# A change to a kernel

A Trainium2 kernel in raw Bass. Each change is traced through the code before it is run; then its result is given, and at the end why.

## The inputs

From the reference program:

~~~python
kernel_name = 'mk_recurrent_d4_jaxref_r8_427dd6'
~~~

The reference program's inputs, by name, type and shape:

~~~text
L0_attn_x: float32 [32, 256, 128]
L0_attn_Wq: float32 [128, 128]
L0_attn_bq: float32 [128]
L0_attn_Wk: float32 [128, 128]
L0_attn_bk: float32 [128]
L0_attn_Wv: float32 [128, 128]
L0_attn_bv: float32 [128]
L0_attn_Wbeta: float32 [128, 16]
L0_attn_bbeta: float32 [16]
L0_attn_Wo: float32 [128, 128]
L0_attn_bo: float32 [128]
L0_ffn_fast_b: float32 [16, 16]
L0_ffn_w_fc: float32 [512, 128]
L0_ffn_w_proj: float32 [128, 512]
L0_ffn_u: float32 [512, 16]
L0_ffn_v: float32 [16, 128]
L0_ffn_gate: float32 []
L1_attn_w_in: float32 [128, 128]
L1_attn_w_out: float32 [128, 128]
L1_attn_w_gate: float32 [128, 128]
L1_attn_b_gate: float32 [128]
L1_attn_log_decay: float32 [64]
L1_attn_frequency: float32 [64]
L1_attn_coupling: float32 [4, 16, 16]
L1_attn_w_mlp1: float32 [512, 128]
L1_attn_b_mlp1: float32 [512]
L1_attn_w_mlp2: float32 [128, 512]
L1_attn_b_mlp2: float32 [128]
L1_attn_ln1_g: float32 [128]
L1_attn_ln1_b: float32 [128]
L1_attn_ln2_g: float32 [128]
L1_attn_ln2_b: float32 [128]
L1_ffn_router_w: float32 [128, 8]
L1_ffn_w1: float32 [8, 128, 512]
L1_ffn_w2: float32 [8, 512, 128]
L1_ffn_bias: float32 [1, 1, 128]
L2_attn_ln1_g: float32 [128]
L2_attn_ln1_b: float32 [128]
L2_attn_in_proj_w: float32 [128, 512]
L2_attn_conv_w: float32 [256, 1, 4]
L2_attn_conv_b: float32 [256]
L2_attn_x_proj_w: float32 [256, 32]
L2_attn_dt_proj_w: float32 [16, 256]
L2_attn_dt_proj_b: float32 [256]
L2_attn_A_log: float32 [256, 16]
L2_attn_D_skip: float32 [256]
L2_attn_out_proj_w: float32 [256, 128]
L2_attn_ln2_g: float32 [128]
L2_attn_ln2_b: float32 [128]
L2_attn_q_w: float32 [128, 128]
L2_attn_k_w: float32 [128, 32]
L2_attn_v_w: float32 [128, 32]
L2_attn_o_w: float32 [128, 128]
L2_attn_ln3_g: float32 [128]
L2_attn_ln3_b: float32 [128]
L2_attn_w1: float32 [128, 512]
L2_attn_w2: float32 [512, 128]
L2_attn_w3: float32 [128, 512]
L2_ffn_W_proj: float32 [128, 128]
L2_ffn_b_proj: float32 [128]
L2_ffn_W_gate: float32 [128, 8]
L2_ffn_W1: float32 [8, 128, 512]
L2_ffn_b1: float32 [8, 512]
L2_ffn_ln1_g: float32 [8, 512]
L2_ffn_ln1_b: float32 [8, 512]
L2_ffn_W2: float32 [8, 512, 128]
L2_ffn_b2: float32 [8, 128]
L2_ffn_ln_g: float32 [128]
L2_ffn_ln_b: float32 [128]
L3_attn_in_proj_w: float32 [512, 128]
L3_attn_in_proj_b: float32 [512]
L3_attn_conv_w: float32 [256, 4]
L3_attn_conv_b: float32 [256]
L3_attn_A_log: float32 [16, 256]
L3_attn_D: float32 [256]
L3_attn_x_proj_w: float32 [96, 256]
L3_attn_dt_proj_w: float32 [256, 64]
L3_attn_dt_proj_b: float32 [256]
L3_attn_out_proj_w: float32 [128, 256]
L3_attn_out_proj_b: float32 [128]
L3_ffn_w_up: float32 [512, 128]
L3_ffn_w_down: float32 [128, 512]
~~~

## The kernel

This version passes the check below. Parts that the changes do not touch are left out, as marked.

~~~python
from contextlib import ExitStack, contextmanager
import concourse.bass as bass
from concourse import mybir
F32 = mybir.dt.float32
BF16 = mybir.dt.bfloat16
ALU = mybir.AluOpType
ACT = mybir.ActivationFunctionType
AX = mybir.AxisListType.X
P = 128
B, T = 32, 256
N = B * T
TILE = 512
# ... lines 13 to 16 left out
def phase(nc, names, inside=None):
    stage = nc.next_id()
    sems = [nc.alloc_semaphore(f"{n}_{stage}") for n in names.split()]
    if inside is not None:
        block, held = inside
        held.extend(sems)
        yield (block, *sems)
        return
    with nc.Block() as block:
        yield (block, *sems)
    nc.clear_and_free_semaphores(sems)
    nc.all_engine_barrier()
# ... lines 29 to 44 left out
def layernorm(nc, tag, src, dst, const, gain=None, shift=None, keep=None, inside=None, after=None, down=False):
    Q = 4
    C = 32
    with ExitStack() as ctx:
# ... lines 49 to 57 left out
        def at(n):
# ... lines 59 to 69 left out
        def _(pe):
            def centre(g):
                for n in range(g * Q, (g + 1) * Q):
                    if n >= 3:
                        pe.wait_ge(copied, n - 2)
                    nc.tensor.matmul(cen[:, n % 3], const["centre"], src[:, tile(at(n))], start=True, stop=True).then_inc(centred, 1)
# ... lines 76 to 89 left out
                    nc.tensor.matmul(spread[:, j], const["first"][j * C:(j + 1) * C], ri[j * C:(j + 1) * C, g % 2],
                                     start=True, stop=True).then_inc(spread_ready, 1)
# ... lines 92 to 172 left out
def weights(nc, groups, name, w, inside=None):
    src, cols = groups[name]
    with nc.sbuf_tensor(f"w_{name}_{nc.next_id()}", [P, src.shape[1]], F32) as sb:
# ... lines 176 to 185 left out
def delta_ffn(nc, w, wfc_t, wproj_t, xn, x_in, x_out, x_slots):
    HH = HL // 2
    PAIRS = STEPS // 2
    NP = NT * PAIRS
    HALF = 2 * HH * D0
    M = 4
    with ExitStack() as ctx:
        def sb(name, shape):
            return ctx.enter_context(nc.sbuf_tensor("d_" + name, shape, F32))
# ... lines 195 to 205 left out
        kb = sb("kb", [P, 2, PAIRS, 2, HALF])
# ... lines 207 to 230 left out
        HS = HH * D0 * D0
        def slot(a, n):
# ... lines 233 to 238 left out
        def _(sp):
            for i in range(NT):
# ... lines 241 to 245 left out
                if 2 <= i < 2 + CLEARS:
                    sp.dma_start(rows_out[i - 2], zeros[:].unsqueeze(1).broadcast_to([P, 4, TILE])).then_inc(cleared, 16)
            sp.wait_ge(cleared, CLEARS * 16)
        @block.tensor
        def _(pe):
            def project(a):
                for n, name in enumerate(("Wq", "Wk", "Wv", "Wbeta")):
# ... lines 253 to 256 left out
                    nc.tensor.matmul(ring[:, slot(a, n)], w[name], xn[:, tile(a)], start=True, stop=True).then_inc(projected, 1)
# ... lines 258 to 294 left out
        def _(act):
# ... lines 296 to 323 left out
            def lift(a):
                act.wait_ge(prepared, a * 2 + 1)
                nc.scalar.activation(kb_up[:, a % 2], kb[:, a % 2], ACT.Copy).then_inc(lifted, 1)
# ... lines 327 to 342 left out
        def _(pool):
# ... lines 344 to 353 left out
            def values(a):
                if not a:
                    pool.wait_ge(turned, 1)
                for f in range(2):
                    G.tensor_tensor(vb[:, a % 2, :, f], by_step(tm[:, a % 2, 2], f), beta(a, f), ALU.mult).then_inc(parts, 1)
            def keys(a):
# ... lines 360 to 364 left out
                for f in range(2):
                    pool.wait_ge(parts, a * 6 + 3 + f)
                    G.tensor_tensor(kb[:, a % 2, :, f], k2[:, a % 2, :, f], beta(a, f), ALU.mult).then_inc(parts, 1)
                pool.wait_ge(parts, a * 6 + 6)
                first, second = (ap[:, a % 2].rearrange("p n f c -> p (n f) c") for ap in (k2, kb))
                G.tensor_tensor(cross[:].rearrange("p nh d -> p (nh d)"), first[:, :, 0:HH * D0], second[:, :, HH * D0:],
                                ALU.mult).then_inc(m_ready, 1)
            def correct(a):
                pool.wait_ge(c_ready, a + 1)
# ... lines 374 to 380 left out
            def queries(i, p):
# ... lines 382 to 386 left out
                G.tensor_tensor(sq_q[:, 2 * p:2 * p + 2], state[:, n % 3],
                                qt.unsqueeze(2).broadcast_to([P, 2 * HL, D0, D0]), ALU.mult).then_inc(sq_ready, 1)
# ... lines 389 to 418 left out
        def _(dve):
# ... lines 420 to 425 left out
            def norms(a):
                dve.wait_ge(sqk_ready, a + 1)
                V.tensor_reduce(nrm[:], sqk[:], AX, ALU.add).then_inc(norm2, 1)
# ... lines 429 to 433 left out
            def overlaps(a):
                dve.wait_ge(m_ready, a + 1)
                V.tensor_reduce(c[:], cross[:], AX, ALU.add).then_inc(c_ready, 1)
            def outputs(i, j):
                dve.wait_ge(sq_ready, i * PAIRS + 2 * j + 2)
                V.tensor_reduce(o_tm[:, j * P:(j + 1) * P], sq_q[:, 4 * j:4 * j + 4].rearrange("p t h e -> p (t h) e"),
                                AX, ALU.add).then_inc(o_part, 1)
# ... lines 441 to 445 left out
            def pair(i, p):
                n = i * PAIRS + p
                old, one, two = state[:, (n + 2) % 3, 1], state[:, n % 3, 0], state[:, n % 3, 1]
                at = [slice(f * HS, (f + 1) * HS) for f in range(2)]
                for f in range(2):
                    dve.wait_ge(state_ready, 2 * n + f + 1)
                    V.tensor_tensor(prod[:, f], old[:, at[f]].unsqueeze(1).broadcast_to([P, 2, HS]),
                                    kb_up[:, i % 2, p, f].rearrange("p (sh e) -> p sh e", e=D0).unsqueeze(2)
                                    .broadcast_to([P, 2 * HH, D0, D0]), ALU.mult).then_inc(stepped, 1)
                for f in range(2):
                    dve.wait_ge(stepped, n * 10 + f + 1)
                    V.tensor_reduce(pred[:, f], prod[:, f], AX, ALU.add).then_inc(stepped, 1)
# ... lines 458 to 460 left out
                for f in range(2):
                    dve.wait_ge(stepped, n * 10 + f + 5)
                    V.tensor_tensor(outer[:, f], upd[:, f].unsqueeze(2).broadcast_to([P, HALF, D0]),
                                    k2[:, i % 2, p, f].rearrange("p (sh e) -> p sh e", e=D0).unsqueeze(2)
                                    .broadcast_to([P, 2 * HH, D0, D0]), ALU.mult).then_inc(stepped, 1)
                if n >= 3:
                    dve.wait_ge(sq_ready, n - 2)
                for f in range(2):
                    dve.wait_ge(stepped, n * 10 + f + 7)
                    V.tensor_tensor(one[:, at[f]], old[:, at[f]], outer[:, f, 0:HS], ALU.add).then_inc(stepped, 1)
                for f in range(2):
                    dve.wait_ge(stepped, n * 10 + f + 9)
                    V.tensor_tensor(two[:, at[f]], one[:, at[f]], outer[:, f, HS:], ALU.add).then_inc(state_ready, 1)
# ... lines 474 to 501 left out
        def sb(name, shape):
            return ctx.enter_context(nc.sbuf_tensor(name, shape, F32))
# ... lines 504 to 552 left out
LAG = 3
# ... lines 554 to 561 left out
class Marks:
    def __init__(self, eng, sem, start=0):
        self.eng, self.sem, self.start, self.n, self.at = eng, sem, start, 0, {}
# ... lines 565 to 567 left out
        self.at[name] = self.n
    def need(self, name):
        self.eng.wait_ge(self.sem, self.start + self.at[name])
# ... lines 571 to 574 left out
def eigen_tables(nc, w, cos_t, sin_t, decay, wa, wb, inside, after):
    with ExitStack() as ctx:
        def sb(name, shape):
            return ctx.enter_context(nc.sbuf_tensor(name, shape, F32))
        ph, tn, hs = sb("et_ph", [P, CH]), sb("et_tn", [P, CH]), sb("et_hs", [P, CH])
        mag = sb("et_mag", [P, 1])
        ps = ctx.enter_context(nc.psum_tensor("et_ps", [P, 2, P], F32))
# ... lines 582 to 618 left out
def eigen_mixer(nc, w, xnn, xn, x1, cos_t, sin_t, decay, wa, wb, inside, after):
    G = 2
    with ExitStack() as ctx:
        def sb(name, shape):
            return ctx.enter_context(nc.sbuf_tensor(name, shape, F32))
# ... lines 624 to 659 left out
        def _(dve):
            dve.sem_inc(beta_used, G)
            dve.sem_inc(done, G)
            with dve.Fori(0, NT // G) as i:
# ... lines 664 to 690 left out
                for j in range(G):
                    m.need(("g", j))
                    at = tile(i * G + j)
                    nc.vector.tensor_tensor(x1[:, at], gate[:, j], xn[:, at], ALU.add).then_inc(done, 1)
E8 = 8
NBLK = N // P
def clear_rows(nc, x_slots):
    with ExitStack() as ctx:
# ... lines 699 to 705 left out
        def _(sp):
            sp.wait_ge(zeroed, 1)
            for i in range(rows_out.shape[0]):
                sp.dma_start(rows_out[i], zeros[:].unsqueeze(1).broadcast_to([P, 4, TILE])).then_inc(cleared, 16)
            sp.wait_ge(cleared, rows_out.shape[0] * 16)
def route(nc, tag, w, router, x_in, tok, topk, capacity, slots, x_slots, counts, inside, weight=None, free=None, x_ready=None):
# ... lines 712 to 714 left out
    with ExitStack() as ctx:
        def sb(name, shape, dt=F32):
            return ctx.enter_context(nc.sbuf_tensor(tag + name, shape, dt))
        ps = ctx.enter_context(nc.psum_tensor(tag + "_ps", [P, R, TILE], F32))
        ps_l = ps[:, 2:6].rearrange("p g (b e) -> p (g b) e", e=32)[:, :, 0:E8]
        ps_c, ps_t = (counts[:, n].rearrange("p (b e) -> p b e", e=E8) for n in range(2))
# ... lines 721 to 723 left out
        mask = sb("mask", [P, NBLK, E8])
        run = sb("run", [P, NBLK, E8])
        tot = sb("tot", [P, NBLK, E8])
        mx = sb("mx", [P, NBLK])
# ... lines 728 to 737 left out
        def _(pe):
            def turn_logits(g):
                pe.wait_ge(moved, g + 1)
                at = ps[:, 2 + g].rearrange("p (j c e) -> p j c e", j=4, e=32)
# ... lines 742 to 755 left out
            def count(k):
# ... lines 757 to 759 left out
                nc.tensor.matmul(counts[:, 1], w["ones"], flat, start=True, stop=True).then_inc(counted, 1)
# ... lines 761 to 793 left out
        def _(pool):
            for k in range(topk):
                pool.wait_ge(placed, k + 1)
                for b in range(NBLK):
                    if k == 0:
                        pool.wait_ge(copied, b // 4 + 1)
                    at = slots[:, k * NBLK + b:k * NBLK + b + 1]
# ... lines 801 to 825 left out
                    ch.then(V.tensor_tensor_scan(run[:, :, e], w["ones"][:, 0:NBLK], tot[:, :, e], 0.0,
                                                 ALU.mult, ALU.add))
# ... lines 828 to 851 left out
        def sb(name, shape, dt=F32):
            return ctx.enter_context(nc.sbuf_tensor("xg_" + name, shape, dt))
# ... lines 854 to 942 left out
def gather_rows(nc, slots, y_slots, tok0, tok1, inside):
    names = " ".join(f"fetched{n}" for n in range(NBLK // 4))
    with phase(nc, names, inside) as (block, *fetched):
        last_slot = y_slots.shape[0] - 1
        @block.gpsimd
        def _(pool):
            for b in range(NBLK):
                for k, tok in enumerate((tok0, tok1)):
                    at = slots[:, k * NBLK + b:k * NBLK + b + 1]
# ... lines 952 to 1051 left out
def layer1(nc, w0, groups, x, xn, x_d, x_slots, y_slots):
    def rows_of(ap):
        return ap.rearrange("p (b c) -> p b c", c=P)
    with ExitStack() as ctx:
        def sb(name, shape, dt=F32):
            return ctx.enter_context(nc.sbuf_tensor("l1_" + name, shape, dt))
# ... lines 1058 to 1061 left out
        with ExitStack() as experts:
# ... lines 1063 to 1067 left out
            with joint(nc) as stage, ExitStack() as mixer:
                def mx(name, shape):
                    return mixer.enter_context(nc.sbuf_tensor("l1_" + name, shape, F32))[:]
                tables = mx("cos", [P, CH]), mx("sin", [P, CH]), mx("decay", [P, TILE]), mx("wa", [P, P]), mx("wb", [P, P])
                with nc.psum_tensor("r1_counts", [P, 2, TILE], F32) as counts:
# ... lines 1073 to 1086 left out
PAD = TAPS - 1
# ... lines 1088 to 1092 left out
UNITS = 2 * GROUPS
# ... lines 1094 to 1121 left out
    def sb(name, shape):
        return ctx.enter_context(nc.sbuf_tensor(("m3_" if l3 else "m2_") + name, shape, F32))
    return (sb("wconv", [P, TAPS, DI]), sb("a_neg", [P, 2 * NSTATE]), None,
            sb("diag_d", [P, 2, P]), sb("conv_bias", [P, 2]), sb("corr", [P, 2, PAD]))
def mamba(nc, w, parts, l3, hp, res, out, bc_d, gate_of=None):
    wconv, a_neg, diag_y, diag_d, conv_bias, corr = parts
    with ExitStack() as ctx:
        def sb(name, shape, dt=F32):
            return ctx.enter_context(nc.sbuf_tensor(("m3_" if l3 else "m2_") + name, shape, dt))
        ps_h = ctx.enter_context(nc.psum_tensor(f"mb{3 if l3 else 2}_h", [P, 2, SG, TILE], F32))
        ps_y = ctx.enter_context(nc.psum_tensor(f"mb{3 if l3 else 2}_y", [P, 2, TILE], F32))
        ps_w = ctx.enter_context(nc.psum_tensor(f"mb{3 if l3 else 2}_w", [P, 2, TILE], F32))
# ... lines 1134 to 1165 left out
        NU = NT * UNITS
        by_pool = [q % (2 if l3 else 4) == 0 for q in range(NU)]
        pool_units = [sum(by_pool[:q]) for q in range(NU + 1)]
        dve_units = [q - pool_units[q] for q in range(NU + 1)]
# ... lines 1170 to 1172 left out
        def _(pe):
# ... lines 1174 to 1180 left out
            def gate(a, h):
                pe.wait_ge(dt_taken, 2 * a + 1 + h)
                if h == out_bank and a >= 2:
                    pe.wait_ge(x_done, a - 1)
# ... lines 1185 to 1201 left out
            def sum_states(q):
# ... lines 1203 to 1205 left out
                else:
                    pe.wait_ge(hc_ready, dve_units[q + 1])
# ... lines 1208 to 1211 left out
            def project_out(i):
                pe.wait_ge(yg_ready, 2 * i + 2)
                pe.wait_ge(dt_taken, 2 * min(i + 2, NT))
                if i == NT - 1:
                    pe.wait_ge(sg_ready, 2 * NT)
                    pe.wait_ge(x_done, i)
# ... lines 1218 to 1220 left out
                mm.then_inc(out_ready, 1)
# ... lines 1222 to 1255 left out
        def _(act):
# ... lines 1257 to 1283 left out
            def step_exp(a, h):
                act.wait_ge(abs_ready, 2 * a + h + 1)
                nc.scalar.activation(sp[:, h], sp[:, h], ACT.Exp, scale=-1.0).then_inc(exp_ready, 1)
            def step_log(a, h):
                act.wait_ge(exp_ready, 2 * a + h + 1)
# ... lines 1289 to 1318 left out
            def decay(q):
# ... lines 1320 to 1323 left out
                if q >= 2 and not by_pool[q - 2]:
                    act.wait_ge(hc_ready, dve_units[q - 1])
# ... lines 1326 to 1339 left out
        def _(sync):
# ... lines 1341 to 1348 left out
            for i in range(NT):
                sync.wait_ge(bcf_ready if l3 else low_ready, i + 1)
                if i >= 2:
                    sync.wait_ge(hc_ready, dve_units[(i - 1) * UNITS])
# ... lines 1353 to 1357 left out
                for g in range(GROUPS):
# ... lines 1359 to 1362 left out
                    for at, dst, done in ((g * SG, bsb, b_in), (NSTATE + g * SG, csb, c_in)):
# ... lines 1364 to 1366 left out
                        if n >= RING and dst is csb:
                            sync.wait_ge(hc_ready, dve_units[free])
# ... lines 1369 to 1379 left out
        def _(pool):
# ... lines 1381 to 1400 left out
            def gate_old(a):
                pool.wait_ge(x_done, a + 1)
# ... lines 1403 to 1430 left out
        def _(dve):
# ... lines 1432 to 1434 left out
            def fix(a, h):
                dve.wait_ge(xs_in, 2 * a + 1 + h)
                at = rows(ps_w[:, h])[:, :, 0:PAD]
                V.tensor_tensor(at, at, corr[:, h].unsqueeze(1).broadcast_to([P, RT, PAD]), ALU.add).then_inc(xs_fixed, 1)
# ... lines 1439 to 1464 left out
            def gated(i):
                if i:
                    dve.wait_ge(out_ready, i)
# ... lines 1468 to 1471 left out
            def finish(i):
                dve.wait_ge(out_ready, i + 1)
                if l3:
                    if i >= 2:
                        dve.wait_ge(sent[i % 2], i // 2 * 16)
                    V.tensor_scalar(so[:, i % 2], ps_w[:, out_bank], w["out_b"], None, ALU.add).then_inc(x_done, 1)
                else:
                    V.tensor_tensor(out[:, tile(i)], ps_w[:, out_bank], res[:, tile(i)], ALU.add).then_inc(x_done, 1)
# ... lines 1480 to 1499 left out
NH, NKV, DH = 16, 4, 8
QPK = NH // NKV
ATT_PARTS = 9 * DH
ATT_BUFS = 3
def fetch_parts(sp, q9, k9, q_d, k_d, j, loaded, parts):
    s = j % ATT_BUFS
    for a in parts:
        at = slice(3 * a * DH, 3 * (a + 1) * DH)
        q_src = q_d[j, :, a].rearrange("(h d) t -> d h t", d=DH)
        for b in range(3):
            sp.dma_start(q9[at.start + b * DH:at.start + (b + 1) * DH, s], q_src).then_inc(loaded, 16)
# ... lines 1511 to 1513 left out
def attention_inputs(nc, w, h, q_d, k_d, v_all, q9, k9):
    D = 4
    STEPS = NT + 2
    with ExitStack() as ctx:
        def sb(name, shape, dt=F32):
            return ctx.enter_context(nc.sbuf_tensor("ai_" + name, shape, dt))
        ps = ctx.enter_context(nc.psum_tensor("ai_ps", [P, 2, 2, TILE], F32))
# ... lines 1521 to 1533 left out
        def _(pe):
            for i in range(NT):
                at, j = tile(i), i % 4
                for n, name in enumerate(("q_w", "q_w_rot")):
                    if i >= 2:
                        pe.wait_ge(q_turned, (i - 2) * 2 + n + 1)
                    nc.tensor.matmul(ps[:, i % 2, n], w[name], h[:, at], start=True, stop=True).then_inc(q_in, 1)
# ... lines 1541 to 1553 left out
        def _(dve):
            V = nc.vector
            V.memset(k9[64:96].rearrange("p j g t -> p (j g t)"), 1.0).then_inc(filled, 1)
            for s in range(STEPS):
                if s < NT:
                    if s >= D:
                        dve.wait_ge(q_split, s - D + 1)
                    for n, name in enumerate(("q_cos", "q_sin")):
                        dve.wait_ge(q_in, s * 2 + n + 1)
                        V.tensor_tensor(rows(prod[:, s % D, n]), rows(ps[:, s % 2, n]),
                                        w[name].unsqueeze(1).broadcast_to([P, RT, T]), ALU.mult).then_inc(q_turned, 1)
                if s < NT and s % 4 == 3:
# ... lines 1566 to 1568 left out
                    for n, name in enumerate(("k_cos", "k_sin")):
                        dve.wait_ge(k_in, a * 2 + n + 1)
                        V.tensor_tensor(rows(kprod[:, n]), rows(ps_k[:, n]),
                                        w[name].unsqueeze(1).broadcast_to([P, RT, T]), ALU.mult).then_inc(k_turned, 1)
# ... lines 1573 to 1623 left out
        def _(sp):
            for i in range(NT):
# ... lines 1626 to 1631 left out
                if 6 <= i < 9:
# ... lines 1633 to 1636 left out
                    fetch_parts(sp, q9, k9, q_d, k_d, 0, loaded, range(i - 6, i - 5))
            sp.wait_ge(loaded, 16 * 18)
            a = NT // 4 - 1
            sp.wait_ge(k_split, a + 1)
            sp.dma_start(k_d[a], ks[:, a % 2]).then_inc(k_out[a % 2], 16)
            for done in q_out:
                sp.wait_ge(done, NT // D * 16)
            for done in k_out:
                sp.wait_ge(done, NT // 4 // 2 * 16)
def attention(nc, w, q_d, k_d, v_all, q9, k9, x):
    BLK = N // P
    PARTS = ATT_PARTS
    RANK = PARTS + 3
    CU = [(n, g, kb) for n in range(BLK) for kb in range(n % 2 + 1) for g in range(NKV)]
# ... lines 1651 to 1657 stand in the diff
    tokens_at = {last[n] + LAG + 2: n for n in range(BLK)}
    heads_at = {last[n] + LAG + 4: n for n in range(BLK)}
    out_at = {last[n] + LAG + (7 if n % 2 else 6): n for n in range(BLK)}
    STEPS = max(out_at) + 1
    with ExitStack() as ctx:
        def sb(name, shape, dt=F32):
            return ctx.enter_context(nc.sbuf_tensor("at_" + name, shape, dt))
        ps_s = ctx.enter_context(nc.psum_tensor("at_ps_s", [P, 2, QPK, T], F32))
        ps_c = ctx.enter_context(nc.psum_tensor("at_ps_c", [P, 2, QPK, P], F32))
        ps_v = ctx.enter_context(nc.psum_tensor("at_ps_v", [P, QPK, P], F32))
        misc = ctx.enter_context(nc.psum_tensor("at_misc", [P, TILE], F32))
        ps_m = ps_s[:, 0, 0, 0:64].bitcast(BF16)
        ps_o = misc[:, 64:208].rearrange("p (c g r) -> p c g r", c=QPK, g=NKV)
        ps_x, ps_w = misc[:, 256:384], misc[:, 384:512]
        vt = sb("vt", [P, 2, 4, NKV, 32])
        pt = sb("pt", [P, 8, QPK, P])
        mx = sb("mx", [P, 2, NH])
        rest = sb("rest", [P, 2, NH])
        nm = sb("nm", [P, 2, P], BF16)
        nmt = sb("nmt", [P, 2, P], BF16)
        ov = sb("ov", [P, 2, QPK, P])
        rc = sb("rc", [P, QPK, NKV])
        on = sb("on", [P, NKV, QPK, DH])
        oh = sb("oh", [P, 2, P])
        maskb = sb("maskb", [P, 2, P], BF16)
# ... lines 1683 to 1691 stand in the diff
            return n // 4 % ATT_BUFS, n % 4 * P, n % 4 // 2 * T
        @block.tensor
        def _(pe):
            pe.wait_ge(consts, 2)
            def scores(n, g):
                slot, col, row = place(n)
                if n % 4 == 0 and g == 0:
                    if n:
                        pe.wait_ge(loaded[slot], (n // 4 - 1) // ATT_BUFS * LOAD + LOAD)
                if n >= 2 and g == (2 if n % 2 else 0):
                    pe.wait_ge(nm_copied, n)
                r = n * NKV + g
                if r >= 2:
                    pe.wait_ge(max_ready, r - 1)
                keys = (n % 2 + 1) * P
                for c in range(0, QPK, 2):
                    nc.tensor.matmul(ps_s[:, g % 2, c:c + 2, keys - P:keys], eyeb[:, 0], maskb[:], start=True, stop=True)
                    for d in (c, c + 1):
                        mm = nc.tensor.matmul(ps_s[:, g % 2, d, 0:keys], q9[0:PARTS, slot, g * QPK + d, col:col + P],
                                              k9[0:PARTS, slot, g, row:row + keys], start=False, stop=True,
                                              skip_group_check=True)
                mm.then_inc(s_ready, 1)
            def turn(n):
                pe.wait_ge(split, n + 1)
                if n == 0:
                    pe.wait_ge(max_ready, 2 * NKV)
                elif n == 1:
                    pe.wait_ge(nm_copied, 1)
                elif n % 2 == 0 and n + 1 < BLK:
                    pe.wait_ge(max_ready, (n + 1) * NKV + 1)
                nc.tensor.transpose(ps_m, nm[:, n % 2], eyeb[:, 0]).then_inc(turned, 1)
            def scores_t(u):
                n, g, kb = CU[u]
                slot, col, row = place(n)
                if u == first[n]:
# ... lines 1727 to 1741 stand in the diff
                        pe.wait_ge(ov_ready, n)
                for g in range(NKV):
                    mm = nc.tensor.matmul(ps_v[32 * g:32 * g + 32], vt[:, n // 4 % 2, n % 4 // 2 * 2 + kb, g], pt[:, (u + g) % 8],
                                          start=kb == 0, stop=kb == n % 2)
                mm.then_inc(v_ready, 1)
            def to_tokens(n):
                pe.wait_ge(ov_ready, n + 1)
                if n:
                    pe.wait_ge(x_done if n % 2 else oh_ready, n)
                picked = w["eye"].rearrange("p (g r) -> p g r", g=NKV)[:, :, 0:9]
                for c in range(QPK):
                    mm = nc.tensor.matmul(ps_o[:, c], ov[:, n % 2, c], picked,
                                          start=True, stop=True)
                mm.then_inc(tok_ready, 1)
            def to_heads(n):
                pe.wait_ge(on_ready, n + 1)
                if n % 2 == 0 and n:
                    pe.wait_ge(x_done, n)
                nc.tensor.transpose(ps_x, on[:].rearrange("p g c d -> p (g c d)"), w["eye"]).then_inc(heads_ready, 1)
            def project(n):
                pe.wait_ge(oh_ready, n + 1)
                if n % 2 and n + 1 < BLK:
                    pe.wait_ge(on_ready, n + 2)
                nc.tensor.matmul(ps_w, w["o_w"], oh[:, n % 2], start=True, stop=True).then_inc(out_ready, 1)
            for n in range(2):
                for g in range(NKV):
                    scores(n, g)
            turn(0)
            turn(1)
            for u in range(STEPS):
                if u < NU:
                    scores_t(u)
                if u in scores_at:
# ... lines 1775 to 1782 stand in the diff
                    to_heads(heads_at[u])
                if u in out_at:
                    project(out_at[u])
        @block.scalar
        def _(act):
            def copy_less(n):
                act.wait_ge(turned, n + 1)
                if n >= 2:
                    act.wait_ge(less[n % 2], n // 2 * 48)
                nc.scalar.copy(nmt[:, n % 2], ps_m).then_inc(nm_copied, 1)
            def copy_heads(n):
                act.wait_ge(heads_ready, n + 1)
                if n >= 2:
                    act.wait_ge(out_ready, n - 1)
                nc.scalar.copy(oh[:, n % 2], ps_x).then_inc(oh_ready, 1)
            copy_less(0)
            copy_less(1)
            for u in range(STEPS):
                if u in copy_at:
                    n = copy_at[u]
                    act.wait_ge(v_ready, (last[n] + 1) // NKV)
                    if n >= 2:
                        act.wait_ge(tok_ready, n - 1)
                    nc.scalar.copy(ov[:, n % 2], ps_v[:]).then_inc(ov_ready, 1)
                if u < NU:
                    act.wait_ge(c_ready, u + 1)
                    if u >= 8:
                        act.wait_ge(v_ready, u // NKV - 1)
                    nc.scalar.activation(pt[:, u % 8], ps_c[:, u % 2], ACT.Exp).then_inc(exp_ready, 1)
                if u in turn_at:
                    copy_less(turn_at[u])
                if u in heads_at:
                    copy_heads(heads_at[u])
        @block.gpsimd
        def _(pool):
            ch = Chain(pool, chain)
            pool.wait_ge(filled, 1)
            def fill(j):
                if j >= 2:
                    pool.wait_ge(v_ready, (last[j * 4 - 5] + 1) // NKV)
                for g in range(NKV):
# ... lines 1824 to 1831 stand in the diff
                    pool.wait_ge(turned, n - 1)
                ch.then(nc.gpsimd.tensor_copy(nm[:, s, 0:NH], mx[:, s]))
                ch.then(nc.gpsimd.tensor_tensor(rest[:, 0], mx[:, s], nm[:, s, 0:NH], ALU.subtract))
# ... lines 1835 to 1841 stand in the diff
            fetch_parts(sp, q9, k9, q_d, k_d, 1, loaded[1], range(1))
            for n in range(BLK):
                slot, col, _row = place(n)
                sp.wait_ge(nm_copied, n + 1)
                if n >= 4 * ATT_BUFS:
                    sp.wait_ge(c_ready, last[n - 4 * ATT_BUFS] + 1)
                for a in range(3):
                    sp.dma_start(q9[PARTS + a:PARTS + a + 1, slot, :, col:col + P], nmt[a * NH:(a + 1) * NH, n % 2])\
                        .then_inc(less[n % 2], 16)
                if n < 2:
                    fetch_parts(sp, q9, k9, q_d, k_d, 1, loaded[1], range(n + 1, n + 2))
                j = n // 4 + 2
                if n % 4 and j < NT:
                    if n % 4 == 1 and j >= ATT_BUFS:
                        sp.wait_ge(c_ready, last[(j - ATT_BUFS) * 4 + 3] + 1)
                    fetch_parts(sp, q9, k9, q_d, k_d, j, loaded[j % ATT_BUFS], range(n % 4 - 1, n % 4))
        @block.vector
        def _(dve):
            V = nc.vector
            V.memset(vt[:].rearrange("p j b g c -> p (j b g c)"), 0.0).then_inc(rc_ready, 1)
            V.memset(nm[:].rearrange("p j c -> p (j c)"), 0.0).then_inc(rc_ready, 1)
            V.tensor_copy(maskb[:], w["causal"].unsqueeze(1).broadcast_to([P, 2, P])).then_inc(consts, 1)
            V.tensor_copy(eyeb[:], w["eye"].unsqueeze(1).broadcast_to([P, QPK, P])).then_inc(consts, 1)
            dve.wait_ge(rc_ready, 2)
            V.memset(vt[:, :, :, :, 0:1], 1.0).then_inc(filled, 1)
            def biggest(n, g):
                r = n * NKV + g
                dve.wait_ge(s_ready, r + 1)
                if g == 0 and n >= 2:
                    dve.wait_ge(split, n - 1)
                V.tensor_reduce(mx[:, n % 2, g * QPK:(g + 1) * QPK], ps_s[:, g % 2, :, 0:(n % 2 + 1) * P], AX, ALU.max,
                                negate=True).then_inc(max_ready, 1)
            def divide(n):
                dve.wait_ge(tok_ready, n + 1)
                V.reciprocal(rc[:], ps_o[:, :, :, 0]).then_inc(rc_ready, 1)
                dve.wait_ge(rc_ready, n + 3)
                if n:
                    dve.wait_ge(heads_ready, n)
                V.tensor_tensor(on[:].rearrange("p g c d -> p c g d"), ps_o[:, :, :, 1:9],
                                rc[:].unsqueeze(3).broadcast_to([P, QPK, NKV, DH]), ALU.mult).then_inc(on_ready, 1)
            def add(n):
                dve.wait_ge(out_ready, n + 1)
                at = slice(n * P, (n + 1) * P)
                V.tensor_tensor(x[:, at], ps_w, x[:, at], ALU.add).then_inc(x_done, 1)
            for n in range(2):
                for g in range(NKV):
                    biggest(n, g)
            for u in range(STEPS):
                if u in scores_at:
                    biggest(*scores_at[u])
                if u in tokens_at:
                    divide(tokens_at[u])
                if u in out_at:
                    add(out_at[u])
def gated_mlp(nc, w, h, s, tok, fetched, x_old, x, inside, after):
    M = 4
    K = NT * M
    lag = 2
    HALF = NT // 2
    turn_at = {n: (n - HALF // 2,) for n in range(HALF // 2, HALF)}
    turn_at.update({8: (4, 5), 9: (6, 7), 10: (8,), 11: (9, 10)})
    turn_at.update({n: (n - 1,) for n in range(12, NT + 1)})
    with ExitStack() as ctx:
        def sb(name, shape):
            return ctx.enter_context(nc.sbuf_tensor("gm_" + name, shape, F32))
# ... lines 1907 to 1912 left out
        (block, up_ready, silu_ready, gated, down_ready, done, totalled, centred, squared, var_ready, std_ready, rstd_ready, scaled,
         turned, g_ready, weighed, final, stored, xo_in0, xo_in1, xo_in2, xo_in3) = ctx.enter_context(phase(
# ... lines 1915 to 1964 left out
        def _(act):
# ... lines 1966 to 1970 left out
            def root(half):
                act.wait_ge(var_ready, (half + 1) * HALF)
                at = slice(half * NBLK // 2, (half + 1) * NBLK // 2)
                nc.scalar.activation(std[:, at], var[:, at], ACT.Sqrt, scale=1.0 / P, bias=w["eps_col"]).then_inc(std_ready, 1)
# ... lines 1975 to 2007 left out
        def _(dve):
            V = nc.vector
            def centre(t):
                dve.wait_ge(fetched[t], 64)
                V.tensor_reduce(four(total, t), four(tok, t), AX, ALU.add).then_inc(totalled, 1)
# ... lines 2013 to 2015 left out
            def variance(t):
                dve.wait_ge(squared, t + 1)
                V.tensor_reduce(four(var, t), sq[:, t % 2], AX, ALU.add).then_inc(var_ready, 1)
            def inverse(half):
                at = slice(half * NBLK // 2, (half + 1) * NBLK // 2)
                dve.wait_ge(std_ready, half + 1)
                V.reciprocal(rstd[:, at], std[:, at]).then_inc(rstd_ready, 1)
# ... lines 2023 to 2063 left out
def centre_experts(nc, w, w1, b1c, mean, inside):
    with ExitStack() as ctx:
        ps = ctx.enter_context(nc.psum_tensor("ce_ps", [P, E8, 4], F32))
# ... lines 2067 to 2099 left out
def experts_norm(nc, w, w1, b1c, w2, x_slots, y_slots, spare):
    M = 4
    C = 32
# ... lines 2103 to 2106 left out
    with ExitStack() as ctx:
        def sb(name, shape, dt=F32):
            return ctx.enter_context(nc.sbuf_tensor("xl_" + name, shape, dt))
# ... lines 2110 to 2142 left out
        def _(pe):
# ... lines 2144 to 2164 left out
            def broadcast(p):
# ... lines 2166 to 2168 left out
                for j in range(2):
                    at = slice(2 * j * C, (2 * j + 1) * C)
                    mm = nc.tensor.matmul(spread[:, j], w["first"][at], ri[at], start=True, stop=True)
# ... lines 2172 to 2265 left out
        def _(dve):
# ... lines 2267 to 2285 left out
            def add_bias(v):
# ... lines 2287 to 2290 left out
                V.tensor_tensor(yo[:, v % 2], down[:, v % 2],
                                w["eb2"][:, e * P:(e + 1) * P].unsqueeze(1).broadcast_to([P, 4, P]), ALU.add).then_inc(y_ready, 1)
# ... lines 2293 to 2314 left out
def layer2(nc, w0, groups, last, r0, r1, x_d, x_slots, y_slots, q_d, k_d, bc_d):
    x, xn = r0[:, 0:N], r1[:, 0:N]
    slots = last.enter_context(nc.sbuf_tensor("l2_slots", [P, NBLK], mybir.dt.uint32))
    with ExitStack() as scan:
        parts = scan_parts(nc, scan, False)
        with ExitStack() as ctx:
# ... lines 2321 to 2329 left out
            with joint(nc) as stage, ExitStack() as inner:
                raw = inner.enter_context(nc.sbuf_tensor("l2_raw", [P, TAPS * DI], F32))
                loaded = load_beside(nc, "raw_loaded", raw[:], groups["once2"][0], stage)
                with nc.psum_tensor("r2_counts", [P, 2, TILE], F32) as counts:
# ... lines 2334 to 2344 left out
    with weights(nc, groups, "attention2", w0) as w:
        layernorm(nc, "ln2b", xn, h, w, w["ln2_g"], w["ln2_b"])
        with ExitStack() as ctx:
            v_all = ctx.enter_context(nc.sbuf_tensor("l2_v", [P, NBLK, NKV * DH], F32))
            q9 = ctx.enter_context(nc.sbuf_tensor("at_q9", [P, ATT_BUFS, NH, TILE], BF16))
# ... lines 2350 to 2352 left out
        with joint(nc) as stage:
            with nc.sbuf_tensor("l2_rows", [P, NBLK, P], F32) as tok:
# ... lines 2355 to 2360 left out
def ternary(nc, tag, w, pairs, inside):
    with ExitStack() as ctx:
# ... lines 2363 to 2365 left out
        ps = ctx.enter_context(nc.psum_tensor(tag + "_ps", [P, len(pairs)], F32))
# ... lines 2367 to 2386 left out
def ffn3(nc, w, w_up, w_down, xn, g, g_d, inside, after):
    M = 4
    Q = 4
    C = 32
# ... lines 2391 to 2397 left out
        def sb(name, shape):
            return ctx.enter_context(nc.sbuf_tensor("f3_" + name, shape, F32))
# ... lines 2400 to 2447 left out
                nc.tensor.matmul(spread[:, j % 2], w["first"][j * C:(j + 1) * C], rin_x[j * C:(j + 1) * C],
                                 start=True, stop=True).then_inc(spreadx_ready, 1)
# ... lines 2450 to 2458 left out
                nc.tensor.matmul(spread[:, j % 2], w["first"][j * C:(j + 1) * C], rin_h[j * C:(j + 1) * C],
                                 start=True, stop=True).then_inc(spreadh_ready, 1)
# ... lines 2461 to 2633 left out
    def sb(name, shape):
        return ctx.enter_context(nc.sbuf_tensor("l3_" + name, shape, F32))
# ... lines 2636 to 2665 left out
def layer0_pieces(np, a):
# ... lines 2667 to 2670 left out
    return {
# ... lines 2672 to 2677 left out
        "fast_bT": a["L0_ffn_fast_b"].T, "gate": np.full((P, 1), a["L0_ffn_gate"], np.float32),
    }
def routing_pieces(np):
    return {
        "tri": np.triu(np.ones((P, P), np.float32)),
        "ones": np.ones((P, P), np.float32),
        "iota8": np.tile(np.arange(-E8, 0, dtype=np.float32), (P, 1)),
# ... lines 2685 to 2687 left out
def layer1_pieces(np, a):
    K2 = 2 * KEIG
    swap = np.r_[KEIG:K2, 0:KEIG]
    couple = np.zeros((2, 4, 16, 2, 4, 16), np.float32)
# ... lines 2692 to 2695 left out
    inner = np.ones((P, TILE), np.float32)
    inner[:, 0::CH] = 0.0
    w_in = a["L1_attn_w_in"].T
    col = lambda v: v.reshape(-1, P).T
    return {
        "w_inT": w_in, "w_inT_sw": w_in[:, swap], "w_gateT": a["L1_attn_w_gate"].T, "b_gate": col(a["L1_attn_b_gate"]),
        "w_outT": a["L1_attn_w_out"].T, "couple": couple, "couple_sw": couple[:, swap],
        "frequency": np.tile(a["L1_attn_frequency"], 2)[:, None], "log_decay": np.tile(a["L1_attn_log_decay"], 2)[:, None],
        "steps": np.tile(np.arange(CH, dtype=np.float32), (P, 1)), "inner": inner,
        "sign": np.repeat(np.array([-1.0, 1.0], np.float32), KEIG)[:, None],
        "ln1_g": col(a["L1_attn_ln1_g"]), "ln1_b": col(a["L1_attn_ln1_b"]),
        "ln2_g": col(a["L1_attn_ln2_g"]), "ln2_b": col(a["L1_attn_ln2_b"]),
        "w_mlp1T": a["L1_attn_w_mlp1"].T, "b_mlp1": col(a["L1_attn_b_mlp1"]),
        "w_mlp2T": a["L1_attn_w_mlp2"].T.reshape(4, P, P).transpose(1, 0, 2).reshape(P, 512),
        "b_mlp2": col(a["L1_attn_b_mlp2"]), "router": quarter(np, a["L1_ffn_router_w"]), "moe_bias": a["L1_ffn_bias"].reshape(P, 1),
# ... lines 2711 to 2714 left out
def mamba_pieces(np, a, tag, l3):
# ... lines 2716 to 2725 left out
    spread = np.zeros((DI, 4, 2 * NSTATE), np.float32)
# ... lines 2727 to 2737 left out
def layer2_pieces(np, a):
    get = lambda name: a["L2_attn_" + name]
    inv = 1.0 / 10000.0 ** (np.arange(0, DH, 2, dtype=np.float32) / DH)
    emb = np.arange(T, dtype=np.float32)[:, None] * np.concatenate([inv, inv])[None].astype(np.float32)
    sign = np.where(np.arange(DH) < DH // 2, -1.0, 1.0)
    cos, sin = np.cos(emb).T, np.sin(emb).T * sign[:, None]
    heads = lambda m: np.tile(m, (NH, 1)).astype(np.float32)
    rot = np.arange(P).reshape(-1, 2, DH // 2)[:, ::-1].reshape(P)
    swap = np.concatenate([np.arange(DH // 2, DH), np.arange(DH // 2)])
    k_w = get("k_w")
    k_rot = k_w.reshape(P, NKV, DH)[:, :, swap].reshape(P, NKV * DH)
    def quarters(m):
        out = np.zeros((P, 4, 4, NKV * DH), np.float32)
        for j in range(4):
            out[:, j, j] = m
        return out.reshape(P, 4 * P)
    col = lambda v: v.reshape(-1, P).T
    scale = 1.0 / np.sqrt(np.float32(DH))
    return {
        "ln2_g": col(get("ln2_g")), "ln2_b": col(get("ln2_b")), "ln3_g": col(get("ln3_g")), "ln3_b": col(get("ln3_b")),
# ... lines 2758 to 2763 stand in the diff
    }
def experts2_pieces(np, a):
    moe = lambda name: a["L2_ffn_" + name]
    col = lambda v: v.reshape(-1, P).T
    experts = lambda m: m.reshape(E8 * 4, P).T
    return {
        "W_proj": moe("W_proj"), "b_proj": col(moe("b_proj")), "W_gate": quarter(np, moe("W_gate")), "b1": experts(moe("b1")),
        "eg": experts(moe("ln1_g")), "eb": experts(moe("ln1_b")), "eb2": np.tile(moe("b2").reshape(1, E8 * P), (P, 1)),
    }
def layer3_pieces(np, a):
    return {"w_upT": a["L3_ffn_w_up"].T,
            "w_downT": a["L3_ffn_w_down"].T.reshape(4, P, P).transpose(1, 0, 2).reshape(P, 512)}
def pack(np, pieces):
    cols, at, n = {}, [], 0
    for name, piece in pieces.items():
        cols[name] = (n, n + piece.shape[1])
        n += piece.shape[1]
        full = np.zeros((P, piece.shape[1]), np.float32)
        full[0:piece.shape[0]] = piece
        at.append(full)
    return np.ascontiguousarray(np.concatenate(at, axis=1)), cols
def groups_of(np, a):
    col = lambda v: v.reshape(-1, P).T
    mamba2, once2 = mamba_pieces(np, a, "L2_attn", False)
    mamba3, once3 = mamba_pieces(np, a, "L3_attn", True)
    mamba2.update({"ln1_g": col(a["L2_attn_ln1_g"]), "ln1_b": col(a["L2_attn_ln1_b"])})
# ... lines 2790 to 2843 left out
~~~

## The check

Each version is built for the chip and then run in the instruction-level simulator with its race detector on. The run must end, and the outputs must be finite and agree with the reference within bounds. A version can fail by a data race, a semaphore race, a deadlock, NaN or inf, wrong values, a read of memory that it has not written, or a refusal by the build. The simulator fills memory that was never written with NaN and refuses most reads of bytes that still belong to an earlier tile.

## Change 1, to the kernel above

~~~diff
--- before.py
+++ after.py
@@ -1651,7 +1651,7 @@
     NU = len(CU)
     first = [min(u for u in range(NU) if CU[u][0] == n) for n in range(BLK)]
     last = [max(u for u in range(NU) if CU[u][0] == n) for n in range(BLK)]
-    LAG = 2
+    LAG = 3
     scores_at = {first[n] + (g + g // 2 if n % 2 else g): (n + 2, g) for n in range(BLK - 2) for g in range(NKV)}
     turn_at = {first[n - 2] + 6: n for n in range(2, BLK)}
     copy_at = {last[n] + LAG: n for n in range(BLK)}
@@ -1683,9 +1683,9 @@
         eyeb = sb("eyeb", [P, QPK, P], BF16)
         (block, consts, filled, loaded0, loaded1, loaded2, less0, less1, v_filled, s_ready, max_ready, chain, split, turned, nm_copied,
          c_ready, exp_ready, v_ready, ov_ready, tok_ready, rc_ready, on_ready, heads_ready, oh_ready, out_ready,
-         x_done) = ctx.enter_context(phase(
+         x_done, masked) = ctx.enter_context(phase(
              nc, "consts filled loaded0 loaded1 loaded2 less0 less1 v_filled s_ready max_ready chain split turned nm_copied "
-             "c_ready exp_ready v_ready ov_ready tok_ready rc_ready on_ready heads_ready oh_ready out_ready x_done"))
+             "c_ready exp_ready v_ready ov_ready tok_ready rc_ready on_ready heads_ready oh_ready out_ready x_done masked"))
         loaded, less = (loaded0, loaded1, loaded2), (less0, less1)
         LOAD = 16 * 18
         def place(n):
@@ -1727,15 +1727,14 @@
                     pe.wait_ge(less[n % 2], (n // 2 + 1) * 48)
                 if u >= 2:
                     pe.wait_ge(exp_ready, u - 1)
-                diagonal = kb == n % 2
                 mm = nc.tensor.matmul(ps_c[:, u % 2], k9[0:RANK, slot, g, row + kb * P:row + (kb + 1) * P],
-                                      q9[0:RANK, slot, g * QPK:(g + 1) * QPK, col:col + P], start=True, stop=not diagonal)
-                if diagonal:
-                    mm = nc.tensor.matmul(ps_c[:, u % 2], maskb[:, 0], eyeb[:], start=False, stop=True)
+                                      q9[0:RANK, slot, g * QPK:(g + 1) * QPK, col:col + P], start=True, stop=True)
                 mm.then_inc(c_ready, 1)
             def values(u):
                 n, _g, kb = CU[u]
                 pe.wait_ge(exp_ready, u + NKV)
+                if kb == n % 2:
+                    pe.wait_ge(masked, (n + 1) * NKV)
                 if kb == 0:
                     pe.wait_ge(v_filled, n // 4 + 1)
                     if n:
@@ -1775,8 +1774,8 @@
                     scores(*scores_at[u])
                 if u in turn_at:
                     turn(turn_at[u])
-                if u % NKV == 1 and NKV < u < NU + LAG:
-                    values(u - NKV - 1)
+                if u % NKV == 2 and NKV < u < NU + LAG:
+                    values(u - NKV - 2)
                 if u in tokens_at:
                     to_tokens(tokens_at[u])
                 if u in heads_at:
@@ -1824,8 +1823,12 @@
                     ins = nc.gpsimd.tensor_copy(vt[:, j % 2, :, g, 1:1 + DH],
                                                 v_all[:, j * 4:j * 4 + 4, g * DH:(g + 1) * DH])
                 ins.then_inc(v_filled, 1)
-            fill(0)
-            for n in range(BLK):
+            visible = w["visible"].unsqueeze(1).broadcast_to([P, QPK, P])
+            def mask(n, g):
+                u = first[n] + n % 2 * NKV + g
+                pool.wait_ge(exp_ready, u + 1)
+                nc.gpsimd.tensor_tensor(pt[:, u % 8], pt[:, u % 8], visible, ALU.min).then_inc(masked, 1)
+            def split_max(n):
                 s = n % 2
                 pool.wait_ge(max_ready, (n + 1) * NKV)
                 if n >= 2:
@@ -1835,7 +1838,17 @@
                 ch.then(nc.gpsimd.tensor_copy(nm[:, s, NH:2 * NH], rest[:, 0]))
                 nc.gpsimd.tensor_tensor(nm[:, s, 2 * NH:3 * NH], rest[:, 0], nm[:, s, NH:2 * NH], ALU.subtract)\
                     .then_inc(split, 1)
-                if n % 4 == 2 and n + 2 < BLK:
+            fill(0)
+            split_max(0)
+            split_max(1)
+            for n in range(BLK):
+                if n % 2 and n + 2 < BLK:
+                    split_max(n + 2)
+                for g in range(NKV):
+                    mask(n, g)
+                    if g == 2 and n % 2 == 0 and n + 2 < BLK:
+                        split_max(n + 2)
+                if n % 4 == 0 and n + 4 < BLK:
                     fill(n // 4 + 1)
         @block.sync
         def _(sp):
@@ -2758,6 +2771,7 @@
         "q_w": get("q_w"), "q_w_rot": get("q_w")[:, rot], "k_w": quarters(k_w), "k_w_rot": quarters(k_rot),
         "v_w": get("v_w"), "o_w": get("o_w"),
         "q_cos": heads(cos * scale), "q_sin": heads(sin * scale), "k_cos": heads(cos), "k_sin": heads(sin),
+        "visible": np.where(np.triu(np.ones((P, P), bool)), 3e38, 0.0).astype(np.float32),
         "moe_g": col(a["L2_ffn_ln_g"]), "moe_b": col(a["L2_ffn_ln_b"]),
         "causal": np.where(np.tril(np.ones((P, P), bool)), 0.0, -1e9).astype(np.float32),
         "gm_w1": get("w1"), "gm_w3": get("w3"), "gm_w2": get("w2").reshape(4, P, P).transpose(1, 0, 2).reshape(P, 512),
~~~

### Trace

1. The diff, in order:
 - Local `LAG` goes from 2 to 3. It moves `copy_at`, `tokens_at`, `heads_at`, `out_at` and `STEPS`, touching `ps_v`, `ov` and bank `misc`.
 - A semaphore `masked` is added.
 - `scores_t` loses the mask matmul into `ps_c`. The single matmul has `start=True, stop=True`.
 - `values` gains `pe.wait_ge(masked, (n + 1) * NKV)` when `kb == n % 2`.
 - `values` moves to `u % NKV == 2`, with argument `u - NKV - 2`.
 - Pool gains `mask(n, g)`, an in-place min on `pt[:, u % 8]`. Its split work becomes `split_max`, and the order of splits and fills changes.
 - The table `visible`, 128 columns, joins `layer2_pieces`.

2. Numbers. `BLK` is 64. Even blocks have 4 units and odd ones 8, so `NU` = 384. first/last: n=0 0/3, n=1 4/11, n=2 12/15, n=3 16/23, n=4 24/27, n=63 376/383. Values calls: step 6 → values(0), 10 → values(4), 14 → values(8), 18 → values(12). The bound `u < NU + LAG` = 387 admits step 386 → values(380), the last group. All 96 groups are issued. `STEPS` = 383 + 3 + 7 + 1 = 394.

3. Mask orientation. `ps_c` has keys on partitions (`k9` stationary) and queries on the free axis. A pair is visible where key ≤ query, which is row ≤ column, or `np.triu`: 3e38 there, 0.0 elsewhere. The removed product was `maskb[:, 0]` transposed times the eye. It put -1e9 above the diagonal of [query, key], the same hidden set. For odd n with kb=0 every key precedes the query, so no mask is due. `u = first[n] + n % 2 * NKV + g` selects kb=1: n=1 gives 8..11. The values agree.

4. Can the unmasked exp do harm? The subtracted maximum covers visible keys only, so a hidden entry may exceed 1. min with 0.0 gives 0 even from a huge number, and visible entries lie far below 3e38. An inf would need a score difference of about 88 in a hidden pair. Scores are scaled by 1/sqrt(8) from normalised activations, so this is unlikely, though the data are not printed.

5. Operand legality. `pt` and `visible` are fp32 in SBUF, and GpSimd touches no PSUM here. `visible` is broadcast by a zero step in a middle dimension, and the partition stays dim 0. `w["visible"]` sits in the same dictionary as `causal`, which is read through the same `w`. The lines that make the group are left out. The table adds 512 bytes per partition.

6. Ordering on `pt`. ACT writes slot u%8 and increments `exp_ready`, and `mask` waits `exp_ready >= u + 1`. PE waits both `exp_ready >= u + NKV` and `masked`. For n=0 that is masked 4, for n=1 kb=1 masked 8, for n=63 masked 256. Pool issues exactly four per block in block order, so (n+1)*4 is reached only when every mask up to n has finished. ACT reuses the slot after `v_ready >= u // NKV - 1`: u=8 needs values(0), u=16 needs values(8). Those reads themselves followed the masks, so Pool's writes precede ACT's rewrite.

7. Does Pool's new order deadlock at the start? Order: fill(0), split 0, split 1, mask(0,0..2), split 2, mask(0,3), fill(1), split 3, mask(1,0..3). Split 2 needs max_ready 12 and turned 1. `scores(2, g)` runs at steps 0..3 and turn(0) is done earlier. PE step 6 runs scores_t(6) (exp_ready 5), turn(2) (split 3, max_ready 13 from scores(3,0) at step 4), then values(0) (masked 4). ACT at step 6 first waits v_ready 1 for copy 0. It has already issued exp 0..5, all that Pool and PE need here. Step 6 completes.

8. Split 3 before mask(1, ·) needs max_ready 16. scores(3,g) is at steps 4, 5, 7, 8. g=2 at step 7 needs nm_copied 3, which ACT supplies in step 6 after the copy and exp(6). values(8) is due only at step 14. turn(3) at 10 needs split 4, available after step 8. This closes.

9. A middle trip. Step 18: turn(4) needs split 5. split_max(4) follows mask(2,2) (exp_ready 15), with max_ready 20 from steps 12..15. max_ready 21 comes from step 16. values(12) needs masked 12 (exp_ready 16) and ov_ready 2. ACT's copy 1 was at step 14, where it waited v_ready 3 from PE's values(8) of that step. ACT's copy 2 at 18 waits v_ready 4 from PE step 18. The exp results it holds back are not needed before then. exp(4k) waits for values issued at step 4k-2, which scores_t of that step reaches with exp_ready 4k-3. No cycle appears.

10. Fills. fill(1) follows n=0 and fill(2) follows n=4, up to fill(15) after n=56: 16 with fill(0), matching `n//4+1` at most 16. fill(2) overwrites `vt` slot 0, used by blocks 0..3. Its wait is v_ready (last[3]+1)/4 = 6, exactly through values(20), issued at step 26. That call needs masked 16, earlier in Pool's queue. turn(6) at step 30 needs split 7, also earlier. No hold on the slot is circular.

11. Splits. `split_max(n)` reuses `nm` after turned n-1, and `biggest(n,0)` reuses `mx` after split n-1, as counted before. Odd n in the loop calls split n+2 up to 63 at n=61, even n up to 62 at n=60. Each of 0..63 is called once, in order. The mask instructions touch neither `rest` nor `nm`.

12. Is bank `misc` disturbed by the lag? Steps for n=0: tokens 8, heads 10, out 12. n=1: 16, 18, 21. n=2: 20, 22, 24. n=3: 28, 30, 33. All move by one, so their mutual order holds. to_tokens(2) at 20 waits oh_ready 2 (ACT 18). project(1) at 21 waits on_ready 3 (DVE 20). to_heads(2) at 22 waits x_done 2 (DVE 21). project(2) at 24 waits oh_ready 3 (ACT 22). to_tokens(3) at 28 waits x_done 3 (DVE 24). These keep PE writes off the bank while ACT or DVE reads it, which the Trainium skill (PSUM) requires by bank and quadrant. DVE's step 20 runs biggest(5,3) and then divide(2), and its inputs come from PE step 20, so it does not block itself.

13. `ps_v` and `ov`. values(16) at step 22 waits ov_ready 3 (copy 2, ACT 18). Copy 3 at 26 waits tok_ready 2 (step 16). At the end, copy 63 at ACT 386 waits v_ready 96 from PE's values(380) of step 386, then tokens 388, heads 390, out 393. This is inside `STEPS`.

14. `ps_c`. The Trainium skill (PSUM) says a `first_mm` matmul clears the bits and overwrites. One full-bank matmul per unit needs no second part. `exp_ready >= u - 1` still guards reuse of the two banks.

15. Weighing. No fault is met first on any printed line. The riskiest new access is Pool's in-place write of `pt[:, u % 8]`. It is closed by `pool.wait_ge(exp_ready, u + 1)` before it, and by `pe.wait_ge(masked, (n + 1) * NKV)` with ACT's `v_ready` wait after it. What remains is the unprinted group lines, total space, and an overflow in a hidden score. The forecast is a pass.

Verdict before the run: it passes the check (chance of passing: 87 in 100).

### Result

The version was refused by the build.

~~~text
AssertionError: tensor_tensor on nc.gpsimd: min with in0 dt.float32, in1 dt.float32 and out dt.float32 has no Pool-engine datapath: with a floating-point out the Pool engine runs only pow, or add, subtract and mult on floating-point inputs (neuron-cc: NCC_IBIR766 "the Pool engine only supports pow/add/subtract/mult for float TensorTensor", or NCC_IXCG966 / NCC_IXCG083 when in0 is a 32- or 64-bit integer); use nc.vector.tensor_tensor
  line 2365, in layer2: attention(nc, w, q_d, k_d, v_all, q9, k9, xn)
  line 1815, in attention: @block.gpsimd
  line 1848, in _: mask(n, g)
  line 1830, in mask: nc.gpsimd.tensor_tensor(pt[:, u % 8], pt[:, u % 8], visible, ALU.min).then_inc(masked, 1)
~~~

## Trying a fix

The build refuses the instruction, before any simulation: `tensor_tensor` on `nc.gpsimd` with `min`, both inputs and the output float32. For a floating-point output the message leaves Pool only pow, or add, subtract and mult. The operand is the change's `ALU.min` in `mask(n, g)`; line 1848 is the first call, line 1830 the instruction. Step 5 checked dtype, memory and broadcast, but not the operation. The printed Pool calls elsewhere use mult, subtract or copies, so the slip occurs once.

A repair has to zero the hidden entries and keep the visible ones with an allowed operation. Multiplying by a 0/1 table does so, but 3e38 must then become 1.0. Moving `min` to the vector engine would put new waits into its queue; multiplying keeps Pool, its semaphore and its order.

~~~diff
--- before.py
+++ after.py
@@ -1828,5 +1828,5 @@
                 u = first[n] + n % 2 * NKV + g
                 pool.wait_ge(exp_ready, u + 1)
-                nc.gpsimd.tensor_tensor(pt[:, u % 8], pt[:, u % 8], visible, ALU.min).then_inc(masked, 1)
+                nc.gpsimd.tensor_tensor(pt[:, u % 8], pt[:, u % 8], visible, ALU.mult).then_inc(masked, 1)
             def split_max(n):
                 s = n % 2
@@ -2772,5 +2772,5 @@
         "v_w": get("v_w"), "o_w": get("o_w"),
         "q_cos": heads(cos * scale), "q_sin": heads(sin * scale), "k_cos": heads(cos), "k_sin": heads(sin),
-        "visible": np.where(np.triu(np.ones((P, P), bool)), 3e38, 0.0).astype(np.float32),
+        "visible": np.triu(np.ones((P, P), np.float32)),
         "moe_g": col(a["L2_ffn_ln_g"]), "moe_b": col(a["L2_ffn_ln_b"]),
         "causal": np.where(np.tril(np.ones((P, P), bool)), 0.0, -1e9).astype(np.float32),
~~~

Mult is on the message's list, and 1.0 leaves each visible exponential unchanged while 0.0 removes each finite hidden one. Waits, table width and buffers stay as they were, and the build had already reached `mask`. The new risk is overflow: min turned inf into 0, but inf times 0.0 is NaN. That needs a hidden score about 88 above the visible maximum, unlikely here. A later ordering fault remains possible, so a pass is likely but not certain. Chance of passing: 86 in 100.

The patched version produced NaN or inf.

~~~text
NonfiniteError: dt.float32@at_ps_c_set:[[1024, 128], [1, 512]]_acted has 2 nonfinite elements, 0.0030517578125%
~~~

### A second try, on top of the first

The refused operation is gone, but the first patch fell short: the overflow its forecast counted as unlikely happens. The message names `at_ps_c` as 128 partitions by 512 elements, one whole `ps_c[:, u % 2]`. Two of 65536 are 0.00305 percent. The suffix `_acted` likely means the result of `ACT.Exp`, so the mask on Pool comes too late, and `min` would have too.

The change removed the mask matmul that put -1e9 on hidden pairs. The subtracted maximum covers visible keys only, so a hidden score can exceed it by more than 88. A repair must bound the score before the exponential. Visible scores are at most about 0, so `Relu` of the negated score, then `Exp` with scale -1.0, gives exp(min(s, 0)). Only units with `kb == n % 2` need it; Pool still masks.

~~~diff
--- before.py
+++ after.py
@@ -1684,7 +1684,7 @@
         (block, consts, filled, loaded0, loaded1, loaded2, less0, less1, v_filled, s_ready, max_ready, chain, split, turned, nm_copied,
          c_ready, exp_ready, v_ready, ov_ready, tok_ready, rc_ready, on_ready, heads_ready, oh_ready, out_ready,
-         x_done, masked) = ctx.enter_context(phase(
+         x_done, masked, clamped) = ctx.enter_context(phase(
              nc, "consts filled loaded0 loaded1 loaded2 less0 less1 v_filled s_ready max_ready chain split turned nm_copied "
-             "c_ready exp_ready v_ready ov_ready tok_ready rc_ready on_ready heads_ready oh_ready out_ready x_done masked"))
+             "c_ready exp_ready v_ready ov_ready tok_ready rc_ready on_ready heads_ready oh_ready out_ready x_done masked clamped"))
         loaded, less = (loaded0, loaded1, loaded2), (less0, less1)
         LOAD = 16 * 18
@@ -1808,5 +1808,11 @@
                     if u >= 8:
                         act.wait_ge(v_ready, u // NKV - 1)
-                    nc.scalar.activation(pt[:, u % 8], ps_c[:, u % 2], ACT.Exp).then_inc(exp_ready, 1)
+                    n, g, kb = CU[u]
+                    if kb == n % 2:
+                        nc.scalar.activation(pt[:, u % 8], ps_c[:, u % 2], ACT.Relu, scale=-1.0).then_inc(clamped, 1)
+                        act.wait_ge(clamped, n * NKV + g + 1)
+                        nc.scalar.activation(pt[:, u % 8], pt[:, u % 8], ACT.Exp, scale=-1.0).then_inc(exp_ready, 1)
+                    else:
+                        nc.scalar.activation(pt[:, u % 8], ps_c[:, u % 2], ACT.Exp).then_inc(exp_ready, 1)
                 if u in turn_at:
                     copy_less(turn_at[u])
~~~

Every diagonal exponential now lies between 0 and 1, whatever the hidden score, and multiplying by 0.0 or 1.0 stays finite. `clamped` counts four per block in unit order, so its wait of `n * NKV + g + 1` orders the in-place read after its write. `exp_ready` still follows the read of `ps_c`, and `v_ready` still guards the slot. A visible maximum slightly above 0 is rounded to 1, a tiny error. One more semaphore and an unseen ordering fault remain as risks. Chance of passing: 86 in 100.

The patched version passed the check.

The run confirms both repairs together: the multiply on Pool and the clamp before `Exp`. The patch cures both faults; it was not run on a chip. Pool still masks and the mask matmul stays off the tensor engine. It gives up the single ACT pass on the 256 diagonal units of 384, which now need `Relu`, a wait and `Exp`. The first try's "unlikely here" proved false. `min` was never run past the build. It would have cut an inf to 0 in `pt`, so "would have too" holds at most for the check, whose message points at the result of `Exp`, ahead of any mask.

## Why change 1 failed

The operation list in the build's message decides the refusal, and step 5 never applied it to `ALU.min`. Neither a semaphore count nor the schedule plays a part. Before the change Pool ran only copies and `ALU.subtract` in `attention`, so the rule was not touched.

Behind the refusal stood a second fault, in the values. Once a hidden score is large enough, the result of `Exp` itself is not finite, before any mask on Pool; `min` would still cut an inf to 0 afterwards, but the multiply does not. A float32 exponential overflows at an argument of about 88, and multiplying inf by 0.0 gives NaN. Before the change, the mask matmul with `maskb[:, 0]` added -1e9 inside `ps_c`, so hidden exponentials came out as 0.

The bound has to stand before `Exp`. Clamping at 0 is enough because each query's visible maximum is already subtracted through `nm`: visible scores lie at 0 or below, apart from rounding.

On a chip. The build refuses this version, so no program exists and nothing reaches a chip.

The trace in hindsight. Step 5 missed the refusal by what it left out; its sentences are true. It said: "`pt` and `visible` are fp32 in SBUF, and GpSimd touches no PSUM here." It checked memory, dtype and the partition dimension, then treated the operand as legal. It never asked whether Pool has `ALU.min` on float32.

The printed code offered a hint short of proof: the other Pool `tensor_tensor` instructions shown use `ALU.mult` or `ALU.subtract`, so no other printed line runs `ALU.min` on that engine. The rule itself stands in the build's message.

Step 4 saw the second fault and dismissed it. It put the threshold at about 88 and called it "unlikely, though the data are not printed". The first try's run showed that the data do reach it. With the data unknown, a bound before the exponential was the safe reading.

Step 15 followed with "No fault is met first on any printed line", which is false for the `ALU.min` line. It also ranked the ordering of `pt` as the riskiest access, when the instruction in that access could not be built.

The recounts in steps 2 and 6 to 13 agree with the code. The refused build could not test them. The patched version keeps that schedule, with one more ACT instruction and wait per diagonal unit, and it passed.

To carry over. When a change puts an elementwise instruction on the Pool engine, check the ALU operation together with the input and output dtypes, besides memory and shape. With a floating-point output, a `tensor_tensor` there may use, as the message puts it, only pow, or add, subtract and mult on floating-point inputs. When a mask moves behind an exponential, bound the hidden scores before it unless they are known to stay below the overflow: multiplying by 0.0 does not remove an inf.
